# A change to a kernel

A Trainium2 kernel in raw Bass. Each change is traced through the code before it is run; then its result is given, and at the end why.

## The inputs

The reference program's inputs, by name, type and shape:

~~~text
x: float32 [8, 100, 256]
ctx_512: float32 [8, 1444, 64]
L0_xattn_Wq: float32 [256, 256]
L0_xattn_Wkv_expand: float32 [512, 64]
L0_xattn_Wout: float32 [256, 256]
L0_ffn_router_w: float32 [8, 256]
L0_ffn_gate_up_proj: float32 [8, 256, 1024]
L0_ffn_down_proj: float32 [8, 512, 256]
L0_ffn_shared_gate_w: float32 [256, 512]
L0_ffn_shared_up_w: float32 [256, 512]
L0_ffn_shared_down_w: float32 [512, 256]
L1_xattn_Wq: float32 [2048, 256]
L1_xattn_w_kc_q: float32 [16, 128, 192]
L1_xattn_w_kc_kv: float32 [16, 128, 64]
L1_xattn_W_qr: float32 [16, 192, 64]
L1_xattn_W_kr: float32 [16, 64, 64]
L1_xattn_Wo: float32 [256, 2048]
L1_ffn_w_gate: float32 [1024, 256]
L1_ffn_w_up: float32 [1024, 256]
L1_ffn_w_down: float32 [256, 1024]
L1_ffn_ln_weight: float32 [1024]
~~~

## The kernel

This version passes the check below. Parts that the changes do not touch are left out, as marked.

~~~python
from contextlib import ExitStack
import concourse.bass as bass
from concourse import mybir
F32 = mybir.dt.float32
F32R = mybir.dt.float32r
BF16 = mybir.dt.bfloat16
ALU = mybir.AluOpType
ACT = mybir.ActivationFunctionType
AX = mybir.AxisListType
B, S, D = 8, 100, 256
T = B * S
HT = T // 2
DC = D // 128
LC, CD = 1444, 64
NH, HD = 16, 16
HS = 32
HG = 4
NG = NH // HG
NE, FI = 8, 512
FM = FI // 128
QK, QB, RD = 128, 192, 64
KT = 12
KP = -(-LC // KT)
KL = LC - (KP - 1) * KT
GH = NH // 2
GQ = GH * S
MT = -(-NH * S // 128)
MN = 482
MSTART = (0, 481, 962)
F1 = 1024
FC = F1 // 128
SLOTS = NG * KT
LAG = 3
KEEP_AT, TURN_AT, SPREAD_AT = 3, 4, 5
X_SLOT = 0
KEY_SLOT = (7, 9, 11)
BIG_SLOT = (1, 4, 7, 10)
LAT_SLOT = (4, 7, 10, 12)
M_SLOT = (14, 18, 22, 24, 26, 28, 30, 32, 34, 36, 37, 39, 40)
MX_SLOT = 42
OUT_SLOT = 8
XQ_SLOT, GU_SLOT = 17, (19, 21)
SQ_SLOT, QH_SLOT = 22, (25, 27, 29, 31)
HQ_SLOT, DOWN_SLOT = 35, 38
X4_SLOT, H_NORM_SLOT = 12, 24
ROTATE_SLOT = (4, 5, 7, 8, 10, 11)
LN_EPS, RMS_EPS, Q_EPS, Q_MAX = 1e-5, 1e-6, 1e-5, 127.0
ROUND = 12582912.0
MASKED = -1e30
ITEMS = (NE + 1) * FM * 2
EBUF = 3
PT_BUF, PS_BUF = 3, 4
KV_BUF = 3
def key_rows(t):
    return KP if t < KL else KP - 1
def key_start(t):
    return t * KP if t <= KL else KL * KP + (t - KL) * (KP - 1)
def m_rows(i):
    return min(128, NH * S - 128 * i)
def max_bank(b, i):
    return 0 if b == 0 and i % 2 else 4
def build(nc, x, ctx_in, wq0, wkv0, wout0, router, gate_up, down, sh_gate, sh_up, sh_down,
          wq1, kcq, kckv, wqr, wkr, wo1, fg, fu, fd, lnw, rope_q, rope_kc, rope_ks, out):
    with ExitStack() as ctx:
        def sem(name):
            return ctx.enter_context(nc.semaphore(name))
        total = 212544
        slab_at = -(-nc.sbuf_base // 64) * 64
        ctx.enter_context(nc.sbuf_tensor("slab", [128, total // 4 + 16], F32))
        cursor = [0]
        def size_of(shape, dt):
            n = 2 if dt == BF16 else 4
            for d in shape[1:]:
                n *= d
            return -(-n // 32) * 32
        def place(name, shape, dt=F32):
            at = cursor[0]
            cursor[0] += size_of(shape, dt)
            assert cursor[0] <= total, (name, cursor[0])
            return nc.alloc_sbuf_tensor_at(name, shape, dt, offset=slab_at + at)
# ... lines 81 to 124 left out
        wo_n = place("wo_n", [128, DC, NH * QK])
        woT = [place(f"woT{i}", [QK, 2, D]) for i in range(2)]
        end_1 = cursor[0]
        cursor[0] = after_fixed
        wq1_n = place("wq1_n", [QK, NH, D])
        kcq_n = place("kcq_n", [QK, NH, QB])
        fw = place("fw", [128, 2 * F1])
        fq = [place(f"fq{i}", [128, 2 * F1], BF16) for i in range(3)]
        end_2 = cursor[0]
        cursor[0] = after_fixed
        kv = [place(f"kv{i}", [KP, KT, 2 * CD + 1], F32R) for i in range(KV_BUF)]
        craw = [place(f"craw{i}", [KP, KT, CD]) for i in range(2)]
        ropekc = place("ropekc", [KP, KT, CD])
        ropeks = place("ropeks", [KP, KT, CD])
        kcos = place("kcos", [KP, 2, CD])
        ksin = place("ksin", [KP, 2, CD])
        kraw = place("kraw", [KP, 2, CD])
        ctu = place("ctu", [128, GQ])
        ct = place("ct", [128, GQ])
        lnw_b = place("lnw_b", [S, F1])
        sums = [place(f"sums{i}", [CD + 1, HT]) for i in range(2)]
        y = [place(f"y{i}", [S, D]) for i in range(2)]
        end_3 = cursor[0]
        after_stage = max(end_1, end_2, end_3)
        cursor[0] = after_stage
        xnT = place("xnT", [128, DC, T])
        xn = place("xn", [S, B, D])
        wqT = place("wqT", [128, DC, NG, 128])
# ... lines 153 to 165 left out
        cursor[0] = turned_once
# ... lines 167 to 171 left out
        cursor[0] = turned_once
        oT = place("oT", [128, DC, S])
        ao = place("ao", [S, D])
        cursor[0] = after_stage + size_of([128, DC, T], F32)
# ... lines 176 to 182 left out
        cursor[0] = after_stage + 3 * size_of([128, DC, T], F32)
        yT = place("yT", [128, DC, T])
        cursor[0] = after_stage
# ... lines 186 to 205 left out
        ps = ctx.enter_context(nc.psum_tensor("ps", [128, 8, 512], F32))
# ... lines 207 to 211 left out
        tails_set = sem("tails_set")
        ld_rk, ld_lnw = sem("ld_rk"), sem("ld_lnw")
# ... lines 214 to 220 left out
        qb_product, qb_kept_a, qb_kept_v = sem("qb_product"), sem("qb_kept_a"), sem("qb_kept_v")
# ... lines 222 to 233 left out
            sem("sc_turned"), sem("sc_kept"), sem("sc_spread"), sem("sc_spread_kept"))
        xr_ready, gu_done, silu_done, h_ready, down_done = (
            sem("xr_ready"), sem("gu_done"), sem("silu_done"), sem("h_ready"), sem("down_done"))
        y_kept_a, y_kept_v, y_turned, x2_ready = sem("y_kept_a"), sem("y_kept_v"), sem("y_turned"), sem("x2_ready")
        var3_ready, rstd3_ready, xn3_ready, x3_turned, x3_kept = (
            sem("var3_ready"), sem("rstd3_ready"), sem("xn3_ready"), sem("x3_turned"), sem("x3_kept"))
        craw_clear, kv_ready, k_turned, k_kept = (
            sem("craw_clear"), sem("kv_ready"), sem("k_turned"), sem("k_kept"))
        qbig_done, rope_done, q_done, q_hi, q_lo = (
            sem("qbig_done"), sem("rope_done"), sem("q_done"), sem("q_hi"), sem("q_lo"))
        m_done, m_reduced, m_turned, m_kept = sem("m_done"), sem("m_reduced"), sem("m_turned"), sem("m_kept")
        max_row = [sem(f"max_row{i}") for i in range(2)]
        s_done, ph_ready, pl_ready, pv_done = (
            sem("s_done"), sem("ph_ready"), sem("pl_ready"), sem("pv_done"))
# ... lines 248 to 257 left out
        SET_UP = 7 + NE
        ST1 = 16
        block = ctx.enter_context(nc.Block())
        def load_expert(sp, e):
            g, d, s = egu[e % EBUF], edn[e % EBUF], ld_e[e % EBUF]
            if e == 0:
                sp.dma_start(g[:, :, 0:FI], sh_gate.rearrange("(c p) n -> p c n", p=128)).then_inc(s, 16)
                sp.dma_start(g[:, :, FI:2 * FI], sh_up.rearrange("(c p) n -> p c n", p=128)).then_inc(s, 16)
                sp.dma_start(d[:, :, :], sh_down.rearrange("(m p) n -> p m n", p=128)).then_inc(s, 16)
            else:
                sp.dma_start(g[:, :, :], gate_up[e - 1].rearrange("(c p) n -> p c n", p=128)).then_inc(s, 16)
                sp.dma_start(d[:, :, :], down[e - 1].rearrange("(m p) n -> p m n", p=128)).then_inc(s, 16)
        def load_ternary(sp, i):
            if i:
                sp.wait_ge(w_scaled, i)
            dst = fw[:, :].rearrange("p (r n) -> p r n", r=2 if i == 2 else FC)
            sp.dma_start(dst, (fg, fu, fd)[i].rearrange("(r p) n -> p r n", p=128)).then_inc(ld_f[i], 16)
        def expert_loaded(e):
            return 32 * (e // EBUF + 1) + (16 if e % EBUF == 0 else 0)
        def load_keys(sp, b):
            if b >= 2:
                sp.wait_ge(kv_ready, KT // 2 * (b - 1))
            c = craw[b % 2]
            sp.dma_start(c[0:KP - 1, :, :], ctx_in[b, 0:(KP - 1) * KT, :].rearrange("(p t) d -> p t d", t=KT)).then_inc(ld_craw[b % 2], 16)
            sp.dma_start(c[KP - 1:KP, 0:KL, :], ctx_in[b, (KP - 1) * KT:LC, :].rearrange("(p t) d -> p t d", t=KL)).then_inc(ld_craw[b % 2], 16)
        def store_y(sp, b):
            sp.wait_ge(y_ready, b + 1)
            sp.dma_start(out[b], y[b % 2][:, :]).then_inc(y_stored[b % 2], 16)
        @block.sync
        def _(sp):
# ... lines 288 to 303 left out
            sp.wait_ge(out0_done, B)
            sp.wait_ge(o0_kept, B)
            sp.wait_ge(x1_ready, B)
            sp.wait_ge(xn2_turned, B)
            for e in range(EBUF):
                load_expert(sp, e)
            load_ternary(sp, 1)
            for e in range(EBUF, NE + 1):
                sp.wait_ge(down_done, 2 * FM * (e - EBUF + 1))
                load_expert(sp, e)
                if e == 5:
                    load_ternary(sp, 2)
            sp.wait_ge(qb_product, NH)
            sp.wait_ge(fq_turned, 6)
            sp.dma_start(ropekc[0:KP - 1, :, :], rope_kc[0:(KP - 1) * KT, :].rearrange("(p t) d -> p t d", t=KT)).then_inc(ld_rk, 16)
            sp.dma_start(ropeks[0:KP - 1, :, :], rope_ks[0:(KP - 1) * KT, :].rearrange("(p t) d -> p t d", t=KT)).then_inc(ld_rk, 16)
            sp.dma_start(lnw_b[:, :], lnw.rearrange("(a n) -> a n", a=1).to_broadcast([S, F1])).then_inc(ld_lnw, 16)
            sp.wait_ge(craw_clear, 2)
            sp.dma_start(ropekc[KP - 1:KP, 0:KL, :], rope_kc[(KP - 1) * KT:LC, :].rearrange("(p t) d -> p t d", t=KL)).then_inc(ld_rk, 16)
            sp.dma_start(ropeks[KP - 1:KP, 0:KL, :], rope_ks[(KP - 1) * KT:LC, :].rearrange("(p t) d -> p t d", t=KL)).then_inc(ld_rk, 16)
            load_keys(sp, 0)
            load_keys(sp, 1)
            for b in range(B):
                sp.wait_ge(m_kept, b + 1)
                if b >= 2:
                    sp.wait_ge(s_done, SLOTS * (b - 1))
                row = ql[b % 2][CD:CD + 1, :].bitcast(F32)
                for i0, n in ((0, MT - 1), (MT - 1, 1)):
                    w = m_rows(i0)
                    sp.dma_start(row[:, 128 * i0:128 * i0 + n * w].rearrange("a (i q) -> a i q", q=w),
# ... lines 334 to 340 left out
            for i in range(2):
                sp.wait_ge(y_stored[i], 16 * B // 2)
        def rotate_keys(pool, step, b, j):
            c, k = craw[b % 2], kv[b % KV_BUF]
            h = CD // 2
            r, t = slice(0, key_rows(2 * j)), slice(2 * j, 2 * j + 2)
            if j == 0:
                pool.wait_ge(ld_craw[b % 2], 32 * (b // 2 + 1))
                if b >= KV_BUF:
                    pool.wait_ge(pv_done, SLOTS * (b - KV_BUF + 1))
            nc.gpsimd.tensor_tensor(kcos[r, :, :], c[r, t, :], ropekc[r, t, :], ALU.mult)
            nc.gpsimd.tensor_tensor(ksin[r, :, 0:h], c[r, t, h:CD], ropeks[r, t, 0:h], ALU.mult)
            step(nc.gpsimd.tensor_tensor(ksin[r, :, h:CD], c[r, t, 0:h], ropeks[r, t, h:CD], ALU.mult))
            step(nc.gpsimd.tensor_tensor(kraw[r, :, :], kcos[r, :, :], ksin[r, :, :], ALU.add))
            step(nc.gpsimd.tensor_copy(k[r, t, CD:2 * CD], kraw[r, :, :]))
            nc.gpsimd.tensor_tensor(k[r, t, 0:CD], kraw[r, :, :], k[r, t, CD:2 * CD].bitcast(F32), ALU.subtract)\
                .then_inc(kv_ready, 1)
            pool.wait_ge(kv_ready, KT // 2 * b + j + 1)
        def norm_x4(pool, power, b):
            pool.wait_ge(var4_ready, b + 1)
            power(rstd4[:, :], veps4[:, :], S).then_inc(rstd4_ready, 1)
        def norm_h(pool, power, b):
            pool.wait_ge(varh_ready, b + 1)
            power(rstdh[:, :], vh[:, :], S).then_inc(rstdh_ready, 1)
        @block.gpsimd
        def _(pool):
            steps = [0]
            def step(ins):
                steps[0] += 1
                ins.then_inc(pool_step, 1)
                pool.wait_ge(pool_step, steps[0])
            def power(dst, src, rows):
                return nc.gpsimd.tensor_tensor(dst, src, mhalf[0:rows, 0:src.shape[1]], ALU.pow)
            step(nc.gpsimd.memset(ident[:, :], 0.0))
            step(nc.gpsimd.affine_select(out=ident[:, :], in_=ident[:, :], compare_op=ALU.not_equal, fill=1.0,
                                         base=0, pattern=[[-1, 128]], channel_multiplier=1))
            nc.gpsimd.tensor_copy(ident_bf[:, :], ident[:, :]).then_inc(set_up, 1)
            nc.gpsimd.memset(mhalf[:, :], -0.5).then_inc(set_up, 1)
            nc.gpsimd.memset(ones[:, :], 1.0).then_inc(set_up, 1)
            nc.gpsimd.memset(wqT[:, :, :, :], 0.0).then_inc(set_up, 1)
            nc.gpsimd.memset(wkT[:, :, :], 0.0).then_inc(set_up, 1)
            nc.gpsimd.memset(vaug[:, :, :, HD:HD + 1], 1.0).then_inc(set_up, 1)
            for e in range(NE):
                nc.gpsimd.memset(order[:, e:e + 1], float(NE - e)).then_inc(set_up, 1)
            step(nc.gpsimd.memset(mask[:, :], 0.0))
            nc.gpsimd.affine_select(out=mask[:, :], in_=mask[:, :], compare_op=ALU.is_ge, fill=MASKED,
# ... lines 387 to 390 left out
            for i in range(B + 2):
                if i < B:
                    pool.wait_ge(s0_max, i + 1)
                    nc.gpsimd.tensor_tensor(sm[i % 2][:, :, :], sm[i % 2][:, :, :],
                                            mx0[i % 2][:, :].unsqueeze(2).to_broadcast([S, NH, S]),
                                            ALU.subtract).then_inc(s0_shifted, 1)
                if i >= 2:
                    b = i - 2
                    pool.wait_ge(var2_ready, b + 1)
                    power(rstd[:, b:b + 1], veps[:, b:b + 1], S).then_inc(rstd2_ready, 1)
            for i in range(3):
                pool.wait_ge(w_abs, i + 1)
                nc.gpsimd.partition_all_reduce(wsum[:, i:i + 1], wcol[:, i:i + 1], 128,
                                               bass.bass_isa.ReduceOp.add).then_inc(w_mean, 1)
                pool.wait_ge(w_quant, 2 * i + 1)
                step(nc.gpsimd.tensor_scalar(fw[:, :], fw[:, :], winv[:, i:i + 1], 1.0, ALU.mult, ALU.min))
                step(nc.gpsimd.tensor_scalar(fw[:, :], fw[:, :], -1.0, ROUND, ALU.max, ALU.add))
                nc.gpsimd.tensor_scalar(fq[i][:, :], fw[:, :], ROUND, None, ALU.subtract).then_inc(w_scaled, 1)
                pool.wait_ge(w_scaled, i + 1)
                pool.wait_ge(w_quant, 2 * i + 2)
            pool.wait_ge(var3_ready, 1)
            power(rstd[:, :], veps[:, :], S).then_inc(rstd3_ready, 1)
            pool.wait_ge(qb_product, NH)
            pool.wait_ge(fq_turned, 6)
            pool.wait_ge(ld_rk, 32)
            for i in range(KV_BUF):
                step(nc.gpsimd.memset(kv[i][:, :, 2 * CD:2 * CD + 1].bitcast(F32), 1.0))
            for i in range(2):
                nc.gpsimd.memset(craw[i][:, :, :], 0.0).then_inc(craw_clear, 1)
                step(nc.gpsimd.memset(nmx[i][:, :], 0.0))
                nc.gpsimd.memset(kh1[i][CD:CD + 1, :].bitcast(F32), 1.0).then_inc(tails_set, 1)
                pool.wait_ge(tails_set, i + 1)
            pool.wait_ge(ld_rk, 64)
            for b in range(2):
                for j in range(KT // 2):
                    rotate_keys(pool, step, b, j)
            for b in range(B):
                for s in range(SLOTS):
                    k = SLOTS * b + s
                    pool.wait_ge(ph_ready, k + 1)
                    if k >= PS_BUF:
                        pool.wait_ge(pv_done, k - PS_BUF + 1)
                    r = slice(0, key_rows(k % KT))
                    nc.gpsimd.tensor_tensor(pl[k % PS_BUF][r, :], pt[k % PT_BUF][r, :], ph[k % PS_BUF][r, :].bitcast(F32),
                                            ALU.subtract).then_inc(pl_ready, 1)
                    if b and s == X4_SLOT:
# ... lines 437 to 447 left out
        def _(pe):
            mm, turn = nc.tensor.matmul, nc.tensor.transpose
            def job_bank(n):
                if n >= 4:
                    pe.wait_ge(w_kept, n - 3)
                return ps[:, 4 + n % 4, :]
# ... lines 454 to 487 left out
            def proj_bank():
                if job >= 4:
                    pe.wait_ge(proj_kept_v if job % 2 else proj_kept_a, (job - 4) // 2 + 1)
                return ps[:, job % 4, :]
            for n in range(2):
# ... lines 493 to 512 left out
            def stage_turn(i):
                pe.wait_ge(st_kept, i + 1 if i < 2 else i - 1 + 2)
                o = ps[:, 4 + i % 2, :]
                if i < 8:
# ... lines 517 to 550 left out
            for step in range(B + 3):
# ... lines 552 to 582 left out
                if 2 <= step <= B + 1:
                    b = step - 2
                    pe.wait_ge(ao_ready, b + 1)
                    if b:
                        pe.wait_ge(xn2_kept, b - 1) if b > 1 else None
                        pe.wait_ge(x1_ready, b)
                    for c in range(DC):
# ... lines 590 to 595 left out
                if step >= 3:
                    b = step - 3
                    pe.wait_ge(xn2_ready, b + 1)
                    pe.wait_ge(x1_ready, min(b + 2, B))
                    for c in range(DC):
                        last = turn(ps[:, 7, S * c:S * c + S], xn[:, b, 128 * c:128 * c + 128], ident[0:S, 0:S])
# ... lines 602 to 611 left out
            for h in range(NH):
                if h >= 4:
                    pe.wait_ge(qb_kept_v if h % 2 else qb_kept_a, (h - 4) // 2 + 1)
                for c in range(DC):
                    last = mm(ps[:, h % 4, QB * c:QB * c + QB], wq1_n[:, h, 128 * c:128 * c + 128], kcq_n[:, h, :],
                              start=True, stop=True)
                last.then_inc(qb_product, 1)
            pe.wait_ge(score_ready, 1)
            for b in range(B):
# ... lines 621 to 658 left out
            for b in range(B):
                if b >= 4:
                    pe.wait_ge(x2_ready, b - 3)
                for c in range(DC):
                    last = turn(ps[0:S, 4 + b % 4, 128 * c:128 * c + 128], yT[:, c, S * b:S * b + S], ident[:, :])
# ... lines 664 to 679 left out
            def turn_x3(b):
                pe.wait_ge(xn3_ready, b + 1)
                for c in range(DC):
                    last = turn(ps[:, 4, S * c:S * c + S], xn3[:, 128 * c:128 * c + 128], ident[0:S, 0:S])
                last.then_inc(x3_turned, 1)
            def q_big(b, g):
                if g == 0:
                    pe.wait_ge(x3_kept, b + 1)
                if NG * b + g:
                    pe.wait_ge(rope_done, NG * b + g)
                for i in range(HG):
                    h = HG * g + i
                    for c in range(DC):
                        mm(ps[:, 4, S * i:S * i + S], wqb[:, c, h, 0:128], x3T[:, c, :], start=c == 0, stop=c == DC - 1)
                for i in range(HG // 2):
                    h = HG * g + 2 * i
                    for c in range(DC):
                        last = mm(ps[:, 5, S * i:S * i + S], wqt[:, c, h:h + 2, :].rearrange("p h q -> p (h q)"),
                                  x3T[:, c, :], start=c == 0, stop=c == DC - 1)
                last.then_inc(qbig_done, 1)
            def q_latent(b, g):
                k = NG * b + g
                pe.wait_ge(rope_done, k + 1)
                if k:
                    pe.wait_ge(q_lo, k)
                if g == 2 and b >= 2:
                    pe.wait_ge(x3_ready, b - 1)
                for i in range(HG):
                    h = HG * g + i
                    for j in range(3):
                        last = mm(ps[0:CD, 6, S * i:S * i + S], amat[:, h, j, :],
                                  xyz[k % 2][:, j, i, :], start=j == 0, stop=j == 2)
                last.then_inc(q_done, 1)
            def turn_keys(b, j):
                pe.wait_ge(kv_ready, KT // 2 * b + 2 * j + 2)
                if 3 * b + j:
                    pe.wait_ge(k_kept, 3 * b + j)
                if j == 0 and b >= 2:
                    pe.wait_ge(c_ready, NG * (b - 1))
                for t in range(4 * j, 4 * j + 4):
                    at = key_start(t) - key_start(4 * j)
                    last = turn(ps[:, 7, at:at + key_rows(t)], kv[b % KV_BUF][0:key_rows(t), t, 0:2 * CD].bitcast(F32),
                                ident[0:key_rows(t), 0:key_rows(t)])
                last.then_inc(k_turned, 1)
            def max_tile(b, i):
                k = MT * b + i
                if i == 0:
                    pe.wait_ge(q_lo, NG * (b + 1))
                    pe.wait_ge(k_kept, 3 * (b + 1))
                behind = 2 if b == 0 and i else 1
                if k >= behind:
                    pe.wait_ge(m_reduced, k - behind + 1)
                w = m_rows(i)
                for n in range(3):
                    last = mm(ps[0:w, max_bank(b, i) + n, 0:MN], qh[b % 2][:, 128 * i:128 * i + w],
                              khl[b % 2][:, MSTART[n]:MSTART[n] + MN], start=True, stop=True)
                last.then_inc(m_done, 1)
            def turn_max(b):
                pe.wait_ge(tails_set, 2)
                pe.wait_ge(m_reduced, MT * (b + 1))
                turn(ps[0:MT, 6, 0:128], nmx[b % 2][:, :], ident[:, :]).then_inc(m_turned, 1)
            def scores(k):
                b, c, t = k // SLOTS, k // KT % NG, k % KT
                if k % SLOTS == 0:
                    pe.wait_ge(max_row[b % 2], 32 * (b // 2 + 1))
                if k >= 2:
                    pe.wait_ge(ph_ready, k - 1)
                keys = slice(key_start(t), key_start(t) + key_rows(t))
                for lhs, rhs, first in ((khl[b % 2], qh[b % 2], True), (kh1[b % 2], ql[b % 2], False)):
                    last = mm(ps[0:key_rows(t), k % 2, 0:HT], lhs[:, keys], rhs[:, HT * c:HT * c + HT],
                              start=first, stop=not first)
                last.then_inc(s_done, 1)
            def values(k):
                b, t, q = k // SLOTS, k % KT, k // KT
                pe.wait_ge(ph_ready, k + 1)
                if t == 0 and q >= 2:
                    pe.wait_ge(c_kept, q - 1)
                r, bank = slice(0, key_rows(t)), ps[:, 2 + q % 2, 0:HT]
                w, hi, lo = kv[b % KV_BUF], ph[k % PS_BUF], pl[k % PS_BUF]
                mm(bank[0:CD + 1, :], w[r, t, CD:2 * CD + 1], hi[r, :], start=t == 0, stop=False)
                mm(bank[0:CD, :], w[r, t, 0:CD], hi[r, :], start=False, stop=False)
                pe.wait_ge(pl_ready, k + 1)
                mm(bank[0:CD + 1, :], w[r, t, CD:2 * CD + 1], lo[r, :], start=False, stop=t == KT - 1).then_inc(pv_done, 1)
            def turn_sums(q):
                pe.wait_ge(sums_kept, q + 1)
                if q:
                    pe.wait_ge(c_ready, q)
                if q % NG == 0 and q // NG + 1 < B:
                    pe.wait_ge(k_kept, 3 * (q // NG + 2))
                for i in range(HG):
                    last = mm(ps[0:S, 7, i:i + 1], sums[q % 2][CD:CD + 1, S * i:S * i + S], ones[CD:CD + 1, 0:1],
                              start=True, stop=True)
                last.then_inc(sums_turned, 1)
            def spread_sums(q):
                a = q % NG // 2
                pe.wait_ge(sums_inverted, q + 1)
                for i in range(HG):
                    last = mm(ps[CD * a:CD * a + CD, 7, S * i:S * i + S], inv[q % 2][:, i:i + 1].to_broadcast([S, CD]),
                              ident[0:S, 0:S], start=True, stop=True)
                last.then_inc(sum_spread, 1)
            def attention_out(b):
                pe.wait_ge(c_ready, NG * (b + 1))
                if b + 2 < B:
                    pe.wait_ge(q_lo, NG * (b + 2) + 2)
                for h in range(GH):
                    last = mm(ps[0:S, 6, 0:D], ct[:, S * h:S * h + S], bmat[:, h, :], start=h == 0, stop=h == GH - 1)
                last.then_inc(o_done, 1)
            def maxima_read(b, s):
                if b + 2 < B:
                    pe.wait_ge(m_reduced, MT * (b + 2) + sum(x < s for x in M_SLOT))
            def turn_xq(b):
                pe.wait_ge(xq_ready, b + 1)
                maxima_read(b, XQ_SLOT)
                o = ps[:, 4, :].bitcast(BF16)
                for c in range(DC):
                    last = turn(o[:, S * c:S * c + S], xq[:, 128 * c:128 * c + 128], ident_bf[0:S, 0:S])
                last.then_inc(xq_turned, 1)
# ... lines 797 to 812 left out
            def turn_hq(b):
                pe.wait_ge(hq_ready, b + 1)
                maxima_read(b, HQ_SLOT)
                o = ps[:, 4, :].bitcast(BF16)
                for f in range(FC):
                    last = turn(o[:, S * f:S * f + S], hq[:, 128 * f:128 * f + 128], ident_bf[0:S, 0:S])
                last.then_inc(hq_turned, 1)
            def ffn_down(b):
                pe.wait_ge(hq_kept, b + 1)
                maxima_read(b, DOWN_SLOT)
                for f in range(FC):
                    last = mm(ps[0:S, 5, 0:D], hqT[:, f, :], wdT[:, f, :], start=f == 0, stop=f == FC - 1)
                last.then_inc(down1_done, 1)
            def feed_forward_read(b, s):
                if s > XQ_SLOT:
                    pe.wait_ge(xq_kept, b + 1)
                if s > GU_SLOT[1]:
                    pe.wait_ge(h1_part, 2 * b + 2)
                if s > HQ_SLOT:
                    pe.wait_ge(hq_kept, b + 1)
                if s > DOWN_SLOT:
                    pe.wait_ge(y_ready, b + 1)
            turn_x3(0)
            q_big(0, 0)
            turn_keys(0, 0)
            for g in range(1, NG):
                q_big(0, g)
                q_latent(0, g - 1)
                if g < 3:
                    turn_keys(0, g)
            q_latent(0, NG - 1)
            pe.wait_ge(tails_set, 2)
            for i in range(MT):
                max_tile(0, i)
            turn_max(0)
            for b in range(B):
                pe.wait_ge(m_kept, b + 1)
                if b >= 2:
                    pe.wait_ge(y_ready, b - 1)
                for s in range(SLOTS):
# ... lines 853 to 899 left out
        def _(act):
            def keep(dst, src, **more):
                return nc.scalar.activation(dst, src, ACT.Copy, **more)
            act.wait_ge(set_up, SET_UP)
# ... lines 904 to 970 left out
            for h in range(0, NH, 2):
                act.wait_ge(qb_product, h + 1)
                o = ps[:, h % 4, 0:DC * QB].rearrange("p (c q) -> p c q", c=DC)
                keep(wqb[:, :, h, :], o[:, :, 0:128])
# ... lines 975 to 996 left out
            def keep_x3(b):
                act.wait_ge(x3_turned, b + 1)
                keep(x3T[:, :, :].rearrange("p c q -> p (c q)"), ps[:, 4, 0:DC * S]).then_inc(x3_kept, 1)
            def keep_q(b, g):
                k = NG * b + g
                act.wait_ge(q_done, k + 1)
                if g == 0 and b >= 2:
                    act.wait_ge(s_done, SLOTS * (b - 1))
                for p in (0, CD):
                    last = nc.scalar.activation(qh[b % 2][p:p + CD, HT * g:HT * g + HT], ps[0:CD, 6, 0:HT], ACT.Copy)
                last.then_inc(q_hi, 1)
            def keep_keys(b, j):
                act.wait_ge(k_turned, 3 * b + j + 1)
                if j == 0 and b >= 2:
                    act.wait_ge(s_done, SLOTS * (b - 1))
                k0 = key_start(4 * j)
                n = key_start(4 * j + 4) - k0
                keep(khl[b % 2][:, k0:k0 + n], ps[:, 7, 0:n])
                keep(kh1[b % 2][0:CD, k0:k0 + n], ps[CD:128, 7, 0:n]).then_inc(k_kept, 1)
            def keep_max(b):
                act.wait_ge(m_turned, b + 1)
                if b >= 2:
                    act.wait_ge(max_row[b % 2], 32 * (b // 2))
                nc.scalar.activation(nmr[b % 2][:, :], ps[0:MT, 6, 0:128], ACT.Copy).then_inc(m_kept, 1)
            def keep_context(q):
                act.wait_ge(pv_done, KT * (q + 1))
                if q >= 2:
                    act.wait_ge(sums_turned, q - 1)
                if q >= NG:
                    act.wait_ge(c_ready, q - NG + 1)
                keep(sums[q % 2][CD:CD + 1, :], ps[CD:CD + 1, 2 + q % 2, 0:HT]).then_inc(sums_kept, 1)
                a = q % NG // 2
                keep(ctu[CD * a:CD * a + CD, HT * (q % 2):HT * (q % 2) + HT], ps[0:CD, 2 + q % 2, 0:HT]).then_inc(c_kept, 1)
            def keep_xq(b):
                act.wait_ge(xq_turned, b + 1)
                o = ps[:, 4, :].bitcast(BF16)
                keep(xqT[:, :, :].rearrange("p c q -> p (c q)"), o[:, 0:DC * S]).then_inc(xq_kept, 1)
            def silu_gate(b):
                act.wait_ge(g_done, b + 1)
                if b:
                    act.wait_ge(hq_ready, b)
                nc.scalar.activation(sg1[:, :].rearrange("p (n q) -> p n q", n=2), ps[0:S, 5:7, :], ACT.Silu,
                                     scale=qsc[:, 2:3]).then_inc(silu1_done, 1)
            def square_h(b):
                act.wait_ge(h1_part, 2 * b + 2)
                nc.scalar.activation(sg1[:, :], h1[:, :], ACT.Square, accum_out=ssq[:, 0:1]).then_inc(h1_square, 1)
            def turn_hq(b):
                act.wait_ge(hq_turned, b + 1)
                o = ps[:, 4, :].bitcast(BF16)
                keep(hqT[:, :, :].rearrange("p f q -> p (f q)"), o[:, 0:FC * S]).then_inc(hq_kept, 1)
            keep_x3(0)
            keep_keys(0, 0)
            for g in range(1, NG):
                keep_q(0, g - 1)
                if g < 3:
                    keep_keys(0, g)
            keep_q(0, NG - 1)
            keep_max(0)
            for b in range(B):
                for s in range(SLOTS):
                    k = SLOTS * b + s
                    act.wait_ge(s_done, k + 1)
                    if k >= PT_BUF:
# ... lines 1060 to 1091 left out
        def _(dve):
            steps = [0]
            tt, ts, stt = nc.vector.tensor_tensor, nc.vector.tensor_scalar, nc.vector.scalar_tensor_tensor
            def step(ins):
                steps[0] += 1
                ins.then_inc(dve_step, 1)
                dve.wait_ge(dve_step, steps[0])
# ... lines 1099 to 1163 left out
            def over(v):
                return v.unsqueeze(2).to_broadcast([S, B, NE])
# ... lines 1166 to 1173 left out
            for h in range(1, NH, 2):
                dve.wait_ge(qb_product, h + 1)
                o = ps[:, h % 4, 0:DC * QB].rearrange("p (c q) -> p c q", c=DC)
                nc.vector.tensor_copy(wqb[:, :, h, :], o[:, :, 0:128])
# ... lines 1178 to 1180 left out
            def scaled_x(e):
                dve.wait_ge(sc_spread_kept, e)
                if e >= 3:
                    dve.wait_ge(gu_done, 2 * FM * (e - 1))
                tt(xr[e % 2][:, :, :], xnT[:, :, :], scB[:, e - 1, :].unsqueeze(1).to_broadcast([128, DC, T]),
                   ALU.mult).then_inc(xr_ready, 1)
            def weight_mean(i):
                dve.wait_ge(ld_f[i], 16)
                nc.vector.tensor_reduce(wcol[:, i:i + 1], fw[:, :], AX.X, ALU.add, apply_absolute_value=True)\
                  .then_inc(w_abs, 1)
                dve.wait_ge(w_mean, i + 1)
                step(ts(wmean[:, i:i + 1], wsum[:, i:i + 1], 1.0 / (F1 * D), Q_EPS, ALU.mult, ALU.max))
                nc.vector.reciprocal(winv[:, i:i + 1], wmean[:, i:i + 1]).then_inc(w_quant, 2)
# ... lines 1194 to 1205 left out
            for n in range(2):
                dve.wait_ge(down_done, ITEMS - 1 + n)
                nc.vector.tensor_copy(yT[:, 1, HT * n:HT * n + HT], ps[:, 2 + n, 0:HT]).then_inc(y_kept_v, 1)
            for b in range(B):
                dve.wait_ge(y_turned, b + 1)
                tt(x_sb[:, b, :], x_sb[:, b, :], ps[0:S, 4 + b % 4, 0:D], ALU.add).then_inc(x2_ready, 1)
            dve.wait_ge(x2_ready, B)
            for b in range(B):
                last = nc.vector.bn_stats(stats[:, b, :], x_sb[:, b, :])
            step(last)
            for b in range(B):
                last = nc.vector.bn_aggr(mv[:, b, :], stats[:, b, :])
            step(last)
            ts(veps[:, :], mv[:, :, 1], LN_EPS, None, ALU.add).then_inc(var3_ready, 1)
            dve.wait_ge(rstd3_ready, 1)
            def norm_x3(b):
                if b:
                    dve.wait_ge(x3_turned, b)
                ts(xn3[:, :], x_sb[:, b, :], mv[:, b, 0:1], rstd[:, b:b + 1], ALU.subtract, ALU.mult).then_inc(xn3_ready, 1)
            def rope(b, g):
                k = NG * b + g
                dve.wait_ge(qbig_done, k + 1)
                if k >= 2:
                    dve.wait_ge(q_done, k - 1)
                o = xyz[k % 2]
                for j in range(2):
                    tt(o[:, j, :, :], ps[:, 4, 0:HT].rearrange("p (i q) -> p i q", i=HG),
                       ropeq[:, j, :].unsqueeze(1).to_broadcast([128, HG, S]), ALU.mult)
                for j in range(2):
                    for a in range(2):
                        last = tt(o[CD * j:CD * j + CD, 2, a:HG:2, :],
                                  ps[CD * a:CD * a + CD, 5, 0:HT // 2].rearrange("p (i q) -> p i q", i=HG // 2),
                                  ropeq[CD * a:CD * a + CD, 2 + j, :].unsqueeze(1).to_broadcast([CD, HG // 2, S]), ALU.mult)
                last.then_inc(rope_done, 1)
            def low_q(b, g):
                k = NG * b + g
                cols = slice(HT * g, HT * g + HT)
                dve.wait_ge(q_hi, k + 1)
                tt(ql[b % 2][0:CD, cols], ps[0:CD, 6, 0:HT], qh[b % 2][0:CD, cols].bitcast(F32), ALU.subtract).then_inc(q_lo, 1)
            def reduce_max(b, i):
                dve.wait_ge(m_done, MT * b + i + 1)
                w = m_rows(i)
                if i == 0 and b >= 2:
                    dve.wait_ge(m_turned, b - 1)
                nc.vector.tensor_reduce(nmx[b % 2][0:w, i:i + 1], ps[0:w, max_bank(b, i):max_bank(b, i) + 3, 0:MN], AX.XY, ALU.max, negate=True)\
                  .then_inc(m_reduced, 1)
            def invert_sums(q):
                dve.wait_ge(sums_turned, q + 1)
                if q >= 2:
                    dve.wait_ge(sum_spread, q - 1)
                nc.vector.reciprocal(inv[q % 2][:, :], ps[0:S, 7, 0:HG]).then_inc(sums_inverted, 1)
            def divide(q):
                dve.wait_ge(sum_spread, q + 1)
                dve.wait_ge(c_kept, q + 1)
                if q >= NG and q % NG == 0:
                    dve.wait_ge(o_done, q // NG)
                a = q % NG // 2
                p, cols = slice(CD * a, CD * a + CD), slice(HT * (q % 2), HT * (q % 2) + HT)
                tt(ct[p, cols], ctu[p, cols], ps[p, 7, 0:HT], ALU.mult).then_inc(c_ready, 1)
            def residual(b):
                dve.wait_ge(o_done, b + 1)
                tt(x_sb[:, b, :], x_sb[:, b, :], ps[0:S, 6, 0:D], ALU.add).then_inc(x3_ready, 1)
                dve.wait_ge(x3_ready, b + 1)
                step(nc.vector.bn_stats(stats4[:, :], x_sb[:, b, :]))
                step(nc.vector.bn_aggr(mv4[:, :], stats4[:, :]))
                ts(veps4[:, :], mv4[:, 1:2], LN_EPS, None, ALU.add).then_inc(var4_ready, 1)
            def quantise_x(b):
# ... lines 1273 to 1283 left out
                ts(qsc[:, 3:4], qsc[:, 4:5], 1.0 / Q_MAX, wmean[0:S, 1:2], ALU.mult, ALU.mult)
                ts(xq[:, :], xn4[:, :], ROUND, Q_MAX, ALU.subtract, ALU.min).then_inc(xq_ready, 1)
            def hidden(b, half):
                dve.wait_ge(silu1_done, b + 1)
                dve.wait_ge(u_done, 2 * b + half + 1)
                cols = slice(512 * half, 512 * half + 512)
                stt(h1[:, cols], ps[0:S, 4, :], qsc[:, 3:4], sg1[:, cols], ALU.mult, ALU.mult).then_inc(h1_part, 1)
            def hidden_norm(b):
                dve.wait_ge(h1_square, b + 1)
                ts(vh[:, :], ssq[:, 0:1], 1.0 / F1, RMS_EPS, ALU.mult, ALU.add).then_inc(varh_ready, 1)
            def quantise_h(b, part):
# ... lines 1295 to 1305 left out
                else:
                    if b:
                        dve.wait_ge(hq_turned, b)
                    ts(hq[:, :], h1[:, :], ROUND, Q_MAX, ALU.subtract, ALU.min).then_inc(hq_ready, 1)
            def result(b):
                dve.wait_ge(down1_done, b + 1)
                if b >= 2:
                    dve.wait_ge(y_stored[b % 2], 16 * (b // 2))
                stt(y[b % 2][:, :], ps[0:S, 5, 0:D], qsc[:, 0:1], x_sb[:, b, :], ALU.mult, ALU.add).then_inc(y_ready, 1)
            norm_x3(0)
            dve.wait_ge(ld_const, 16)
            dve.wait_ge(ld_lnw, 16)
            rope(0, 0)
            for g in range(1, NG):
                rope(0, g)
                low_q(0, g - 1)
            low_q(0, NG - 1)
            norm_x3(1)
            dve.wait_ge(tails_set, 2)
            for i in range(MT):
                reduce_max(0, i)
            for b in range(B):
                for s in range(SLOTS):
                    if (b or s >= KT) and s % KT == TURN_AT:
                        invert_sums(NG * b + s // KT - 1)
                    if (b or s >= KT) and s % KT == SPREAD_AT:
                        divide(NG * b + s // KT - 1)
                    if b + 1 < B:
# ... lines 1334 to 1364 left out
def rope_tables():
    import numpy as np
    def table(length, dim):
        inv = (np.float32(1.0) / np.power(np.float32(10000.0), np.arange(0, dim, 2, dtype=np.float32) / np.float32(dim))).astype(np.float32)
        f = np.arange(length, dtype=np.float32)[:, None] * inv[None, :]
        return np.repeat(np.sin(f), 2, axis=-1), np.repeat(np.cos(f), 2, axis=-1)
# ... lines 1371 to 1376 left out
    rope_q[:, 2] = np.tile(cos_q[:, 128:QB].T, (2, 1))
    rope_q[:, 3] = np.tile(turned[:, 128:QB].T, (2, 1))
# ... lines 1379 to 1381 left out
_INS = ['x', 'ctx_512', 'L0_xattn_Wq', 'L0_xattn_Wkv_expand', 'L0_xattn_Wout', 'L0_ffn_router_w',
# ... lines 1383 to 1385 left out
def kernel(**inputs):
# ... lines 1387 to 1393 left out
    for name in _INS + list(tables):
        a = _np.ascontiguousarray(tables[name] if name in tables else inputs[name])
        arrays[f"in_{name}_dram"] = a
        args.append(nc.dram_tensor(f"in_{name}_dram", a.shape, _mybir.dt.from_np(a.dtype), kind="ExternalInput").ap())
    args.append(nc.dram_tensor("out_0_dram", (B, S, D), F32, kind="ExternalOutput").ap())
# ... lines 1399 to 1402 left out
~~~

## The check

Each version is built for the chip and then run in the instruction-level simulator with its race detector on. The run must end, and the outputs must be finite and agree with the reference within bounds. A version can fail by a data race, a semaphore race, a deadlock, NaN or inf, wrong values, a read of memory that it has not written, or a refusal by the build. The simulator fills memory that was never written with NaN and refuses most reads of bytes that still belong to an earlier tile.

## Change 1, to the kernel above

~~~diff
--- before.py
+++ after.py
@@ -57,8 +57,11 @@
     return t * KP if t <= KL else KL * KP + (t - KL) * (KP - 1)
 def m_rows(i):
     return min(128, NH * S - 128 * i)
+FREE_FROM = next(i for i in range(MT) if (128 * (i + 1) - 1) // HT + 1 == NG)
 def max_bank(b, i):
-    return 0 if b == 0 and i % 2 else 4
+    return 4 if b or (i >= FREE_FROM and i % 2) else 0
+def groups_for(i):
+    return (min(128 * (i + 1), NH * S) - 1) // HT + 1
 def build(nc, x, ctx_in, wq0, wkv0, wout0, router, gate_up, down, sh_gate, sh_up, sh_down,
           wq1, kcq, kckv, wqr, wkr, wo1, fg, fu, fd, lnw, rope_q, rope_kc, rope_ks, out):
     with ExitStack() as ctx:
@@ -128,22 +131,26 @@
         cursor[0] = after_fixed
         wq1_n = place("wq1_n", [QK, NH, D])
         kcq_n = place("kcq_n", [QK, NH, QB])
+        after_qb = cursor[0]
         fw = place("fw", [128, 2 * F1])
         fq = [place(f"fq{i}", [128, 2 * F1], BF16) for i in range(3)]
         end_2 = cursor[0]
         cursor[0] = after_fixed
-        kv = [place(f"kv{i}", [KP, KT, 2 * CD + 1], F32R) for i in range(KV_BUF)]
+        kv = [place(f"kv{i}", [KP, KT, 2 * CD + 1], F32R) for i in range(2)]
         craw = [place(f"craw{i}", [KP, KT, CD]) for i in range(2)]
         ropekc = place("ropekc", [KP, KT, CD])
         ropeks = place("ropeks", [KP, KT, CD])
         kcos = place("kcos", [KP, 2, CD])
         ksin = place("ksin", [KP, 2, CD])
         kraw = place("kraw", [KP, 2, CD])
+        y = [place(f"y{i}", [S, D]) for i in range(2)]
+        assert cursor[0] <= after_qb
+        cursor[0] = after_qb
+        kv += [place(f"kv{i}", [KP, KT, 2 * CD + 1], F32R) for i in range(2, KV_BUF)]
         ctu = place("ctu", [128, GQ])
         ct = place("ct", [128, GQ])
         lnw_b = place("lnw_b", [S, F1])
         sums = [place(f"sums{i}", [CD + 1, HT]) for i in range(2)]
-        y = [place(f"y{i}", [S, D]) for i in range(2)]
         end_3 = cursor[0]
         after_stage = max(end_1, end_2, end_3)
         cursor[0] = after_stage
@@ -237,8 +244,8 @@
         y_kept_a, y_kept_v, y_turned, x2_ready = sem("y_kept_a"), sem("y_kept_v"), sem("y_turned"), sem("x2_ready")
         var3_ready, rstd3_ready, xn3_ready, x3_turned, x3_kept = (
             sem("var3_ready"), sem("rstd3_ready"), sem("xn3_ready"), sem("x3_turned"), sem("x3_kept"))
-        craw_clear, kv_ready, k_turned, k_kept = (
-            sem("craw_clear"), sem("kv_ready"), sem("k_turned"), sem("k_kept"))
+        kv_ready, k_turned, k_kept = (
+            sem("kv_ready"), sem("k_turned"), sem("k_kept"))
         qbig_done, rope_done, q_done, q_hi, q_lo = (
             sem("qbig_done"), sem("rope_done"), sem("q_done"), sem("q_hi"), sem("q_lo"))
         m_done, m_reduced, m_turned, m_kept = sem("m_done"), sem("m_reduced"), sem("m_turned"), sem("m_kept")
@@ -308,21 +315,19 @@
             for e in range(EBUF):
                 load_expert(sp, e)
             load_ternary(sp, 1)
+            sp.wait_ge(qb_product, NH)
+            for dst, src in ((ropekc, rope_kc), (ropeks, rope_ks)):
+                sp.dma_start(dst[0:KP - 1, :, :], src[0:(KP - 1) * KT, :].rearrange("(p t) d -> p t d", t=KT)).then_inc(ld_rk, 16)
+                sp.dma_start(dst[KP - 1:KP, 0:KL, :], src[(KP - 1) * KT:LC, :].rearrange("(p t) d -> p t d", t=KL)).then_inc(ld_rk, 16)
+            load_keys(sp, 0)
+            load_keys(sp, 1)
             for e in range(EBUF, NE + 1):
                 sp.wait_ge(down_done, 2 * FM * (e - EBUF + 1))
                 load_expert(sp, e)
                 if e == 5:
                     load_ternary(sp, 2)
-            sp.wait_ge(qb_product, NH)
             sp.wait_ge(fq_turned, 6)
-            sp.dma_start(ropekc[0:KP - 1, :, :], rope_kc[0:(KP - 1) * KT, :].rearrange("(p t) d -> p t d", t=KT)).then_inc(ld_rk, 16)
-            sp.dma_start(ropeks[0:KP - 1, :, :], rope_ks[0:(KP - 1) * KT, :].rearrange("(p t) d -> p t d", t=KT)).then_inc(ld_rk, 16)
             sp.dma_start(lnw_b[:, :], lnw.rearrange("(a n) -> a n", a=1).to_broadcast([S, F1])).then_inc(ld_lnw, 16)
-            sp.wait_ge(craw_clear, 2)
-            sp.dma_start(ropekc[KP - 1:KP, 0:KL, :], rope_kc[(KP - 1) * KT:LC, :].rearrange("(p t) d -> p t d", t=KL)).then_inc(ld_rk, 16)
-            sp.dma_start(ropeks[KP - 1:KP, 0:KL, :], rope_ks[(KP - 1) * KT:LC, :].rearrange("(p t) d -> p t d", t=KL)).then_inc(ld_rk, 16)
-            load_keys(sp, 0)
-            load_keys(sp, 1)
             for b in range(B):
                 sp.wait_ge(m_kept, b + 1)
                 if b >= 2:
@@ -398,6 +403,13 @@
                     b = i - 2
                     pool.wait_ge(var2_ready, b + 1)
                     power(rstd[:, b:b + 1], veps[:, b:b + 1], S).then_inc(rstd2_ready, 1)
+            pool.wait_ge(qb_product, NH)
+            for i in range(2):
+                step(nc.gpsimd.memset(kv[i][:, :, 2 * CD:2 * CD + 1].bitcast(F32), 1.0))
+            pool.wait_ge(ld_rk, 64)
+            for b in range(2):
+                for j in range(KT // 2):
+                    rotate_keys(pool, step, b, j)
             for i in range(3):
                 pool.wait_ge(w_abs, i + 1)
                 nc.gpsimd.partition_all_reduce(wsum[:, i:i + 1], wcol[:, i:i + 1], 128,
@@ -410,20 +422,13 @@
                 pool.wait_ge(w_quant, 2 * i + 2)
             pool.wait_ge(var3_ready, 1)
             power(rstd[:, :], veps[:, :], S).then_inc(rstd3_ready, 1)
-            pool.wait_ge(qb_product, NH)
             pool.wait_ge(fq_turned, 6)
-            pool.wait_ge(ld_rk, 32)
-            for i in range(KV_BUF):
+            for i in range(2, KV_BUF):
                 step(nc.gpsimd.memset(kv[i][:, :, 2 * CD:2 * CD + 1].bitcast(F32), 1.0))
             for i in range(2):
-                nc.gpsimd.memset(craw[i][:, :, :], 0.0).then_inc(craw_clear, 1)
                 step(nc.gpsimd.memset(nmx[i][:, :], 0.0))
                 nc.gpsimd.memset(kh1[i][CD:CD + 1, :].bitcast(F32), 1.0).then_inc(tails_set, 1)
                 pool.wait_ge(tails_set, i + 1)
-            pool.wait_ge(ld_rk, 64)
-            for b in range(2):
-                for j in range(KT // 2):
-                    rotate_keys(pool, step, b, j)
             for b in range(B):
                 for s in range(SLOTS):
                     k = SLOTS * b + s
@@ -724,11 +729,11 @@
             def max_tile(b, i):
                 k = MT * b + i
                 if i == 0:
-                    pe.wait_ge(q_lo, NG * (b + 1))
                     pe.wait_ge(k_kept, 3 * (b + 1))
-                behind = 2 if b == 0 and i else 1
-                if k >= behind:
-                    pe.wait_ge(m_reduced, k - behind + 1)
+                if i == 0 or b == 0:
+                    pe.wait_ge(q_lo, NG * b + (NG if b else groups_for(i)))
+                if k:
+                    pe.wait_ge(m_reduced, k - 1 if b == 0 and i >= FREE_FROM else k)
                 w = m_rows(i)
                 for n in range(3):
                     last = mm(ps[0:w, max_bank(b, i) + n, 0:MN], qh[b % 2][:, 128 * i:128 * i + w],
@@ -832,18 +837,22 @@
                     pe.wait_ge(hq_kept, b + 1)
                 if s > DOWN_SLOT:
                     pe.wait_ge(y_ready, b + 1)
+            turn_keys(0, 0)
             turn_x3(0)
             q_big(0, 0)
-            turn_keys(0, 0)
-            for g in range(1, NG):
-                q_big(0, g)
-                q_latent(0, g - 1)
-                if g < 3:
-                    turn_keys(0, g)
-            q_latent(0, NG - 1)
+            turn_keys(0, 1)
+            q_big(0, 1)
+            q_latent(0, 0)
+            turn_keys(0, 2)
             pe.wait_ge(tails_set, 2)
-            for i in range(MT):
-                max_tile(0, i)
+            for g in range(NG):
+                if g + 2 < NG:
+                    q_big(0, g + 2)
+                if g + 1 < NG:
+                    q_latent(0, g + 1)
+                for i in range(MT):
+                    if groups_for(i) == g + 1:
+                        max_tile(0, i)
             turn_max(0)
             for b in range(B):
                 pe.wait_ge(m_kept, b + 1)
@@ -1044,13 +1053,13 @@
                 act.wait_ge(hq_turned, b + 1)
                 o = ps[:, 4, :].bitcast(BF16)
                 keep(hqT[:, :, :].rearrange("p f q -> p (f q)"), o[:, 0:FC * S]).then_inc(hq_kept, 1)
+            keep_keys(0, 0)
             keep_x3(0)
-            keep_keys(0, 0)
+            keep_keys(0, 1)
+            keep_q(0, 0)
+            keep_keys(0, 2)
             for g in range(1, NG):
-                keep_q(0, g - 1)
-                if g < 3:
-                    keep_keys(0, g)
-            keep_q(0, NG - 1)
+                keep_q(0, g)
             keep_max(0)
             for b in range(B):
                 for s in range(SLOTS):
@@ -1316,14 +1325,19 @@
             dve.wait_ge(ld_const, 16)
             dve.wait_ge(ld_lnw, 16)
             rope(0, 0)
-            for g in range(1, NG):
-                rope(0, g)
-                low_q(0, g - 1)
-            low_q(0, NG - 1)
+            rope(0, 1)
+            low_q(0, 0)
+            for g in range(NG):
+                if g + 2 < NG:
+                    rope(0, g + 2)
+                if g + 1 < NG:
+                    low_q(0, g + 1)
+                if g == 0:
+                    dve.wait_ge(tails_set, 2)
+                for i in range(MT):
+                    if groups_for(i) == g + 1:
+                        reduce_max(0, i)
             norm_x3(1)
-            dve.wait_ge(tails_set, 2)
-            for i in range(MT):
-                reduce_max(0, i)
             for b in range(B):
                 for s in range(SLOTS):
                     if (b or s >= KT) and s % KT == TURN_AT:
~~~

### Trace

1. The hunks in order.
 - Constants: `FREE_FROM` and a new `max_bank` change the PSUM banks of the batch 0 maxima; `groups_for` gives each tile's group.
 - Layout: `kv0`, `kv1`, `craw`, the rope tables, `kcos`/`ksin`/`kraw` and `y` are packed under `after_qb`. `kv2`, `ctu`, `ct`, `lnw_b` and `sums` start at `after_qb`.
 - Semaphores: `craw_clear` is dropped.
 - SP: the `ld_rk` loads and `load_keys` 0 and 1 move to just after `load_ternary(sp, 1)`, behind `qb_product`.
 - Pool: the ones columns of `kv0`/`kv1` and the first twelve `rotate_keys` calls move ahead of the ternary loop. The `craw` memset is removed.
 - PE: `max_tile` waits change, and batch 0 interleaves `q_big`, `q_latent` and `max_tile`. `turn_keys(0, 0)` goes first.
 - ACT and DVE: matching reorderings of `keep_*`, `rope`, `low_q` and `reduce_max`.

2. Constants. HT = 400, NG = 4, MT = 13. `groups_for`: i = 0..2 give 1, i = 3..5 give 2, i = 6..8 give 3 (i = 8 ends at column 1151), i = 9..12 give 4. `FREE_FROM`: the first i with (128(i+1)-1)//400+1 = 4 is i = 9 (1279//400 = 3). Batch 0 banks start at 0 for i = 0..8, 10 and 12, and at 4 for i = 9 and 11. Every tile belongs to exactly one group, so none is skipped.

3. Space. `kv` is 12·129·4 = 6192, rounded to 6208. Under `after_qb`: 2·6208 + 2·3072 + 2·3072 + 3·512 + 2·1024 = 28288. `wq1_n` is 16384 and `kcq_n` is 12288, which makes 28672. The assertion holds with 384 bytes left. `end_3` is 28672 + 6208 + 3200 + 3200 + 4096 + 3200 = 48576. `end_2` is 28672 + 8192 + 12288 = 49152, so `after_stage` does not grow.

4. Does the early use of that region overwrite live data? `kv0`, `kv1`, `craw` and the rope tables lie over `wq1_n` and `kcq_n`. Their printed readers are the PE products ending in `last.then_inc(qb_product, 1)`. Both SP and Pool wait for `qb_product` at NH = 16 before writing. `fw` and `fq` lie above `after_qb` and are not touched. `kv2` lies over `fw`, and its memset still follows `fq_turned` 6. `lnw_b` also follows `fq_turned` 6. These close.

5. Does removing the `craw` memset expose unwritten bytes? KP = 121 and KL = 4. Partition 120 receives only t = 0..3, in `craw` and in both rope tables. `rotate_keys` takes `key_rows(2 * j)` rows: j = 0 and 1 (t = 0..3) read 121 rows, j = 2..5 read 120. `turn_keys` and `values` slice by `key_rows(t)`. The unwritten tail of partition 120 is never read.

6. Can Pool reach the ternary loop? Its new stream after the `B + 2` loop is: `pool.wait_ge(qb_product, NH)`, two memsets with `step`, `pool.wait_ge(ld_rk, 64)`, twelve `rotate_keys`, then `for i in range(3)`. `ld_rk` reaches 64 only through four SP DMAs of 16 each.

7. Where SP issues those four. The SP stream reads: three `load_expert` calls, `load_ternary(sp, 1)`, `sp.wait_ge(qb_product, NH)`, then the rope loads. `load_ternary` begins `if i: sp.wait_ge(w_scaled, i)`, so for i = 1 SP stops until `w_scaled` is at least 1, before any `ld_rk` DMA.

8. Who raises `w_scaled`? The printed increment is Pool's `nc.gpsimd.tensor_scalar(fq[i][:, :], fw[:, :], ROUND, None, ALU.subtract).then_inc(w_scaled, 1)`, inside `for i in range(3)`, now behind `pool.wait_ge(ld_rk, 64)`. Could an omitted line raise it sooner? The wait guards the reload of `fw`, whose last read is that very instruction, and Pool itself waits `w_scaled` at i + 1 right after it. A second source could make both waits ambiguous. Nothing on the page supplies one.

9. The values at the stop: `w_scaled` = 0, `ld_rk` = 0. SP waits `w_scaled` ≥ 1 and needs Pool's trip i = 0. Pool waits `ld_rk` ≥ 64 and needs SP past `load_ternary(sp, 1)`. Each engine has its own instruction stream and meets the others only through semaphores, as the Trainium skill's architecture page says, so neither can step over its wait. In the old order Pool ran trip 0 before asking for `ld_rk`, and SP asked for `w_scaled` 1 with nothing owed to Pool. The cycle is new and does not depend on timing.

10. Could a fault be met earlier? Before the stop the only new accesses are the two memsets of column 128 in `kv0` and `kv1`, over `wq1_n`, after `qb_product` 16. They are ordered, and `step` follows each.

11. Later places. Tile 9 uses banks 4..6: `q_lo` 4 means bank 6 has been read, and `q_latent(0, 3)` waited for `rope_done` 4, which frees 4 and 5. Tile 10 waits `m_reduced` 9, so tile 8 has left bank 0. Tile 12 waits 11, so tile 10 is out. Tile 11 waits 10, which covers tile 9. At b = 1, i = 0 the wait is 13, all of batch 0. DVE's reductions follow PE's order, and `tails_set` 2 comes before the first. These close.

12. `turn_keys(0, 0)` now precedes `turn_x3(0)`, so it no longer sits behind `xn3_ready`. Bank 7 is also read by DVE's `x2_ready` addition for b = 3 and 7, and `kv_ready` would come early. Does a wait stand between? PE lines 664 to 679 are left out, so this remains open; it lies well past the stop.

13. Weighing. The SP and Pool cycle is certain on every schedule and comes first. The bank 7 question is only possible, and the run cannot reach it. The forecast is a deadlock: SP on `w_scaled` ≥ 1, Pool on `ld_rk` ≥ 64, with the other engines then starving behind them.

Verdict before the run: it deadlocks (chance of passing: 3 in 100).

### Result

The version deadlocked.

~~~text
DeadlockException: Deadlock detected!
simulate(): machine quiescent with 41 timeline(s) still parked — deadlock:
  Core 0: PL waits for SP, SP waits for PL.
  Core 0: PL is stuck at I-391 (EventSemaphore, just before kernel.py:356): ld_rk (Sem117) is 0 and must be >= 64. SP I-227 (DMACo
~~~

## Trying a fix

Step 9 found this cycle: the message's Pool wait at 0 of 64 on `ld_rk` is its Pool side; the SP entry is cut. The ternary load must follow the rope and key loads. Step 12's bank 7 gap, which the deadlock hid, gets an `x2_ready` wait.

~~~diff
--- before.py
+++ after.py
@@ -315,5 +315,4 @@
             for e in range(EBUF):
                 load_expert(sp, e)
-            load_ternary(sp, 1)
             sp.wait_ge(qb_product, NH)
             for dst, src in ((ropekc, rope_kc), (ropeks, rope_ks)):
@@ -322,4 +321,5 @@
             load_keys(sp, 0)
             load_keys(sp, 1)
+            load_ternary(sp, 1)
             for e in range(EBUF, NE + 1):
                 sp.wait_ge(down_done, 2 * FM * (e - EBUF + 1))
@@ -838,4 +838,5 @@
                 if s > DOWN_SLOT:
                     pe.wait_ge(y_ready, b + 1)
+            pe.wait_ge(x2_ready, B)
             turn_keys(0, 0)
             turn_x3(0)
~~~

SP now issues all four `ld_rk` loads and both key loads owing Pool nothing; Pool then reaches trip 0 and raises `w_scaled`. `qb_product` precedes the expert work on PE, so that wait closes no new cycle. `x2_ready` ends at B without needing `turn_keys`, so the PE wait can pass and covers bank 7. Space is unchanged. The main risk is an overlap or order in left-out lines, now reached for the first time. Chance of passing: 82 in 100.

The patched version passed the check.

The run confirms that the SP and Pool cycle is gone: the patch cures it and keeps the rope and key loads early (not run on a chip). "Step 12's bank 7 gap, which the deadlock hid" states as fact a guess at left-out PE lines; no run tested the `x2_ready` hunk alone.

## Why change 1 failed

A wait never ends when an increment that it still needs sits behind another engine's wait for something that the waiter does only after its own wait. The rule comes from the code; the architecture page says that engines have their own instruction streams and synchronize only through semaphores, so a chip would hang too (not run). Before the change, Pool's ternary loop stood ahead of its wait for the rope loads, and that order kept SP's wait safe.

The trace in hindsight. The forecast was right, and steps 7 to 9 decided it.

Step 12 is true that bank 7 is read for b = 3 and 7, but its open question can be narrowed. The printed `pe.wait_ge(x2_ready, b - 3)` at b = 7 waits for 4, so the bank 7 read for b = 3 has finished; only b = 7 stays open. That doubt rests on left-out PE lines, and no run settles it. In the patched version `pe.wait_ge(x2_ready, B)` before `turn_keys(0, 0)` closes it whatever those lines hold.

To carry over. When loads and their consumer are moved earlier on two engines, list every wait now in front of each, including waits inside helpers such as `load_ternary`, and follow each one to the instruction that must raise it and to the waits in front of that instruction. The chain must not come back to the wait that it started from, through any number of engines. An increment behind the other engine's new wait is harmless where that wait can be met first, as `w_scaled` is in the patched version.
